# A change to a kernel

A Trainium2 kernel in raw Bass. Each change is traced through the code before it is run; then its result is given, and at the end why.

## The kernel

This version passes the check below. Parts that the changes do not touch are left out, as marked.

~~~python
from contextlib import ExitStack
import concourse.bass as bass
from concourse import mybir
ALU = mybir.AluOpType
ACT = mybir.ActivationFunctionType
AX = mybir.AxisListType
F32 = mybir.dt.float32
F32R = mybir.dt.float32r
I32 = mybir.dt.int32
P = 128
EPS = 1e-5
MAX_THRESHOLD = 0.25
ENGINES = 5
TINY = 1e-38
EXPERT_BANK = (3, 4, 5, 4)
class Graph:
    def __init__(self, n, half, par):
        self.n, self.half, self.par = n, half, par
    def plus(self, k):
        total = self.par + k
        return Graph(self.n + k, self.half + total // 2, total % 2)
def wait_from(eng, sem, value):
    if not (isinstance(value, int) and value <= 0):
        eng.wait_ge(sem, value)
def pairs_of_graphs(eng, body, first, last):
    with eng.Fori(first // 2, last // 2) as half:
        for par in range(2):
            body(Graph(half * 2 + par, half, par))
def split_product(pe, out, lhs, rhs, first, last):
    (lhs_hi, lhs_lo), (rhs_hi, rhs_lo) = lhs, rhs
    pe.matmul(out, lhs_lo, rhs_hi, start=first, stop=False)
    pe.matmul(out, lhs_hi, rhs_lo, start=False, stop=False)
    return pe.matmul(out, lhs_hi, rhs_hi, start=False, stop=last)
def build(nc, x, adj, nodemask, Wqk, Wv, W_gate, b_gate, W_thr, b_thr, W_exp, b_exp,
          W1, b1, W2, b2, W3, b3, moe_weights, moe_indices, moe_w1, moe_w2, out):
    B, N, D = x.shape
    A = Wqk.shape[1] // 2
    E = W_gate.shape[1]
    ME, _, F = moe_w1.shape
    T, TOP = moe_indices.shape
    KD = D // P
    KF = F // P
    TT = T // P
    SLOTS = 256
    HALVES = SLOTS // P
    TILES = (T * TOP + ME * (SLOTS - 1)) // SLOTS
    NG = TT * TOP
    MAXT = T * TOP // SLOTS
    INV = 1.0 / float(A) ** 0.5
    assert N == P and D == A == 2 * P and E == ME == 8
    xg = nc.dram_tensor("routed_x", [TILES * SLOTS, D], F32)
    yg = nc.dram_tensor("routed_y", [TILES * SLOTS, D], F32)
    ctx = ExitStack()
    with ctx:
        def sb(name, shape, dt=F32, stack=ctx):
            return stack.enter_context(nc.sbuf_tensor(name, shape, dt))
        sems = {}
        def sem(name):
            if name not in sems:
                sems[name] = ctx.enter_context(nc.semaphore(name))
            return sems[name]
        bank = [ctx.enter_context(nc.psum_tensor(f"bank{i}", [P, 512], F32)) for i in range(8)]
# ... lines 63 to 70 left out
        NGATE = E + 2
# ... lines 72 to 85 left out
        ends = [sb(f"ends{i}", [P, ME]) for i in range(2)]
        counts = sb("counts", [P, ME])
        ntiles = sb("ntiles", [P, ME])
        base = sb("base", [P, ME])
        steps_i = sb("steps_i", [P, MAXT], I32)
        steps_f = sb("steps_f", [P, MAXT])
        tiles_i = sb("tiles_i", [P, TILES], I32)
        tiles_f = sb("tiles_f", [P, TILES])
        slot_f = sb("slot_f", [P, NG])
        slot_i = sb("slot_i", [P, NG], I32)
        texp_f = sb("texp_f", [P, TILES])
        texp_i = sb("texp_i", [P, TILES], I32)
# ... lines 98 to 140 left out
        gwT = sb("gwT", [E, P])
        adjTs = [sb(f"adjTs{i}", [P, P]) for i in range(2)]
        sup = [sb(f"sup{i}", [P, D]) for i in range(3)]
        hid = [sb(f"hid{i}", [P, D]) for i in range(2)]
        hid_hi = [sb(f"hid_hi{i}", [P, D], F32R) for i in range(2)]
        hid_lo = [sb(f"hid_lo{i}", [P, D], F32R) for i in range(2)]
        sx = sb("sx", [P, D])
        sidx = sb("sidx", [P, TOP], I32)
        wmx = sb("wmx", [B, 1])
        wneg = sb("wneg", [B, 1])
        wrow = sb("wrow", [B, P])
        wsm = sb("wsm", [B, 1])
        wrc = sb("wrc", [B, 1])
        prow = sb("prow", [B, P])
        early = ExitStack()
        v_all = sb("v_all", [P, B * D], F32, early)
        adjT_all = sb("adjT_all", [P, B * P], F32, early)
        early.close()
        late = ExitStack()
        mx = sb("mx", [P, HALVES * D], F32, late)
        mxn = sb("mxn", [P, HALVES * D], F32, late)
# ... lines 162 to 169 stand in the diff
        facc = [sb(f"facc{i}", [P, D], F32, late) for i in range(2)]
        fo = [sb(f"fo{i}", [P, D], F32, late) for i in range(2)]
        late.close()
        setup = ExitStack()
        qkv_raw = sb("qkv_raw", [P, KD * (2 * A + D)], F32, setup)
        qkT = sb("qkT", [P, 2 * KD * D], F32, setup)
        gnn_raw = sb("gnn_raw", [P, 3 * KD * D], F32, setup)
        mv_f = sb("mv_f", [P, KD * 2 * D], F32, setup)
        onehot = sb("onehot", [P, ME * NG], F32, setup)
        scan = [sb(f"scan{i}", [P, ME * NG], F32, setup) for i in range(2)]
        ranks = sb("ranks", [P, ME * NG], F32, setup)
        cmp_n = sb("cmp_n", [P, ME * MAXT], F32, setup)
        cmp_t = sb("cmp_t", [P, TILES * ME], F32, setup)
        setup.close()
        mvh, mvl = (t[:, :].rearrange("p (k n) -> p k n", k=KD) for t in (mv_hi, mv_lo))
        gnh, gnl = (t[:, :].rearrange("p (l k n) -> p l k n", l=3, k=KD) for t in (gnn_hi, gnn_lo))
        HW = KD * F
        exh, exl = (wsplit[:, i * 2 * HW:(i + 1) * 2 * HW].rearrange("p (k n) -> p k n", k=KD) for i in range(2))
        m1h, m1l = (wsplit[:, i * HW:(i + 1) * HW].rearrange("p (k n) -> p k n", k=KD) for i in range(2))
        m2h, m2l = (wsplit[:, (2 + i) * HW:(3 + i) * HW].rearrange("p (k n) -> p k n", k=KF) for i in range(2))
        oh3 = onehot[:, :].rearrange("p (e g) -> p e g", e=ME)
        sc3 = [s[:, :].rearrange("p (e g) -> p e g", e=ME) for s in scan]
        rk3 = ranks[:, :].rearrange("p (e g) -> p e g", e=ME)
        block = ctx.enter_context(nc.Block())
# ... lines 194 to 199 stand in the diff
            eng.sem_inc(sem("passed"), 1)
        def norm_stats(dve, src, bufs, name, n):
            st, mean_var, _, _ = bufs
            step = sem(name + "_step")
            nc.vector.bn_stats(st[:, :], src).then_inc(step, 1)
            own_wait(dve, (step, n * 2 + 1))
            nc.vector.bn_aggr(mean_var[:, :], st[:, :]).then_inc(step, 1)
        def norm_rstd(pool, bufs, name, n):
            _, mean_var, veps, rs = bufs
            own_wait(pool, (sem(name + "_step"), n * 2 + 2))
            nc.gpsimd.tensor_scalar(veps[:, :], mean_var[:, 1:2], EPS, None, ALU.add).then_inc(
                sem(name + "_veps"), 1)
            pool.wait_ge(sem(name + "_veps"), n + 1)
            nc.gpsimd.tensor_tensor(rs[:, :], veps[:, :], minus_half[:, :], ALU.pow).then_inc(
                sem(name + "_rstd"), 1)
        def norm_apply(dve, src, dst, bufs, name, n):
            _, mean_var, _, rs = bufs
            dve.wait_ge(sem(name + "_rstd"), n + 1)
            nc.vector.tensor_scalar(dst, src, mean_var[:, 0:1], rs[:, 0:1], ALU.subtract, ALU.mult).then_inc(
                sem(name + "_normed"), 1)
        LNA, LNB = (stats, mv, veps, rstd), (statsb, mvb, vepsb, rstdb)
        @block.sync
        def _(sp):
# ... lines 223 to 250 left out
            for i in range(TILES * HALVES):
                sp.dma_start(xg[i * P:(i + 1) * P, :], zeros[:, :]).then_inc(sem("slots_zeroed"), 16)
            phase_end(sp, 1)
            def load1(g):
                wait_from(sp, sem("a_normed"), g.n - 1)
                sp.dma_start(xin[g.par][:, :], x[bass.ds(g.n, 1)].rearrange("o p d -> (o p) d")).then_inc(
                    sem(f"x_in{g.par}"), 16)
                wait_from(sp, sem("a_turned"), g.n - 1)
                sp.dma_start(adjin[g.par][:, :], adj[bass.ds(g.n, 1)].rearrange("o p d -> (o p) d")).then_inc(
# ... lines 260 to 262 left out
            pairs_of_graphs(sp, load1, 2, B)
            phase_end(sp, 2)
            def load2(g):
                wait_from(sp, sem("x1_ready"), g.n - 1)
                sp.dma_start(xin[g.par][:, :], x[bass.ds(g.n, 1)].rearrange("o p d -> (o p) d")).then_inc(
                    sem(f"x_in{g.par}"), 16)
            def store(g):
                sp.wait_ge(sem("x3_ready"), g.n + 1)
                sp.dma_start(out[bass.ds(g.n, 1)].rearrange("o p d -> (o p) d"), xo[g.par][:, :]).then_inc(
                    sem(f"x3_out{g.par}"), 16)
            def step(g):
                load2(g.plus(2))
                store(g.plus(-2))
            for n in range(4):
                load2(Graph(n, n // 2, n % 2))
            pairs_of_graphs(sp, step, 2, B - 2)
            for n in range(B - 2, B + 2):
                store(Graph(n - 2, n // 2 - 1, n % 2))
            for par in range(2):
                sp.wait_ge(sem(f"x3_out{par}"), 16 * (B // 2))
            phase_end(sp, 3)
            def load_rows(j):
                for h in range(HALVES):
                    wait_from(sp, sem(f"m{h}_normed"), j)
# ... lines 287 to 298 stand in the diff
                    sem("w2_in"), 16)
            def store_tile(j):
# ... lines 301 to 317 stand in the diff
            phase_end(sp, 4)
            def load3(g):
                wait_from(sp, sem("f1"), g.n - 1)
                sp.dma_start(fx[g.par][:, :], out[bass.ds(g.n, 1)].rearrange("o p d -> (o p) d")).then_inc(
                    sem(f"fx_in{g.par}"), 16)
            def store3(g):
                sp.wait_ge(sem("f2"), g.n + 1)
                sp.dma_start(out[bass.ds(g.n, 1)].rearrange("o p d -> (o p) d"), fo[g.par][:, :]).then_inc(
                    sem(f"fo_out{g.par}"), 16)
            def step3(g):
                load3(g)
                store3(g.plus(-2))
            for n in range(2):
                load3(Graph(n, 0, n))
            pairs_of_graphs(sp, step3, 2, TT)
            for n in range(TT, TT + 2):
                store3(Graph(n - 2, n // 2 - 1, n % 2))
            for par in range(2):
                sp.wait_ge(sem(f"fo_out{par}"), 16 * (TT // 2))
        @block.gpsimd
        def _(pool):
# ... lines 339 to 349 left out
            nc.gpsimd.iota(steps_i[:, :], pattern=[[SLOTS, MAXT]], base=0, channel_multiplier=0).then_inc(
                sem("iotas_set"), 1)
            nc.gpsimd.iota(tiles_i[:, :], pattern=[[1, TILES]], base=0, channel_multiplier=0).then_inc(
# ... lines 353 to 356 left out
            with pool.Fori(1, B) as n:
# ... lines 358 to 375 left out
            def step(g, a=True, nxt=True, nx2=True, b1=True, b2=True, routed=None):
                if nxt:
                    norm_rstd(pool, LNA, "c", g.n + 1)
                if b1:
                    add_b3(g.plus(-1))
                if nx2:
                    attend(g.plus(2))
                if b2:
                    split_hidden(1, g.plus(-2))
                if routed is not None:
                    (scatter if g.par else route)(routed)
                if b1:
                    split_hidden(0, g.plus(-1))
                if a:
                    norm_rstd(pool, LNB, "d", g.n)
            def route(c):
                own_wait(pool, (sem("scattered"), c * (16 * TOP)))
                pool.dma_start(sx[:, :], out[bass.ds(c, 1)].rearrange("o p d -> (o p) d")).then_inc(
                    sem("sx_in"), 16)
                nc.gpsimd.tensor_copy(sidx[:, :], slot_i[:, bass.ds(c * TOP, TOP)]).then_inc(sem("sidx_ready"), 1)
            def scatter(c):
                own_wait(pool, (sem("sx_in"), (c + 1) * 16), (sem("sidx_ready"), c + 1))
                for k in range(TOP):
                    nc.gpsimd.indirect_dma_start(
                        out=xg[:, :], out_offset=bass.IndirectOffsetOnAxis(ap=sidx[:, k:k + 1], axis=0),
# ... lines 401 to 405 left out
            step(Graph(0, 0, 0), b1=False, b2=False)
            step(Graph(1, 0, 1), b2=False)
            pairs_of_graphs(pool, step, 2, LEAD)
            for par in range(2):
                pool.wait_ge(sem(f"x3_out{par}"), 16 * (TT // 2))
            pool.wait_ge(sem("slots_zeroed"), 16 * TILES * HALVES)
            def routed_pair(half):
                g = Graph(half * 2, half, 0)
                step(g, routed=half - LEAD // 2)
                step(g.plus(1), routed=half - LEAD // 2)
            routed_pair(LEAD // 2)
            with pool.Fori(LEAD // 2 + 1, LEAD // 2 + TT) as half:
                routed_pair(half)
            pairs_of_graphs(pool, step, LEAD + 2 * TT, B - 2)
            step(Graph(B - 2, B // 2 - 1, 0), nx2=False)
            step(Graph(B - 1, B // 2 - 1, 1), nxt=False, nx2=False)
            step(Graph(B, B // 2, 0), a=False, nxt=False, nx2=False)
            step(Graph(B + 1, B // 2, 1), a=False, nxt=False, nx2=False, b1=False)
            pool.wait_ge(sem("scattered"), 16 * TOP * TT)
            phase_end(pool, 3)
# ... lines 426 to 446 stand in the diff
                nc.gpsimd.tensor_copy(sidx[:, :], slot_i[:, bass.ds(g.n * TOP, TOP)]).then_inc(
                    sem("gidx_ready"), 1)
                own_wait(pool, (sem("gidx_ready"), g.n + 1))
                for k in range(TOP):
                    nc.gpsimd.indirect_dma_start(
                        out=fy[g.par][k][:, :], out_offset=None, in_=yg[:, :],
                        in_offset=bass.IndirectOffsetOnAxis(ap=sidx[:, k:k + 1], axis=0)).then_inc(
                        sem(f"fy_in{g.par}"), 16)
                own_wait(pool, (sem(f"fy_in{g.par}"), (g.half + 1) * (16 * TOP)))
            for n in range(2):
                gather(Graph(n, 0, n))
            pairs_of_graphs(pool, gather, 2, TT)
        @block.scalar
        def _(act):
            def copy_const(dst, src, name):
                return nc.scalar.copy(dst, src).then_inc(sem(name), 1)
            act.wait_ge(sem("experts_in"), 16 * E)
            for i in range(2):
                copy_const(exh[:, i, :], wraw[:, i * 2 * P * 8:(i + 1) * 2 * P * 8], "experts_hi")
            act.wait_ge(sem("gnn_in"), 48)
# ... lines 467 to 472 left out
            def first(g):
# ... lines 474 to 476 left out
                nc.scalar.copy(adjT_all[:, bass.ds(g.n * P, P)], bank[2 + g.par][:, 0:P]).then_inc(
# ... lines 478 to 482 left out
            def second(g):
                act.wait_ge(sem("qv_done"), g.n + 1)
                nc.scalar.copy(v_all[:, bass.ds(g.n * D, D)], bank[4 + g.par][:, D:2 * D]).then_inc(
# ... lines 486 to 489 left out
            def both(g):
                first(g)
                second(g.plus(-1))
            first(Graph(0, 0, 0))
            both(Graph(1, 0, 1))
            pairs_of_graphs(act, both, 2, B)
# ... lines 496 to 506 left out
            def scale_v(g):
                wait_from(act, sem("x1_ready"), g.n)
                nc.scalar.activation(pv[:, :], v_all[:, bass.ds(g.n * D, D)], ACT.Copy,
                                     scale=p_all[:, bass.ds(g.n, 1)]).then_inc(sem("pv_ready"), 1)
            def take_adj(g):
                wait_from(act, sem("x3_summed"), g.n - 1)
                nc.scalar.copy(adjTs[g.par][:, :], adjT_all[:, bass.ds(g.n * P, P)]).then_inc(
# ... lines 514 to 522 left out
            def relu(l, g):
# ... lines 524 to 526 left out
                for dst in (hid_hi[l], hid[l]):
                    for c in range(KD):
                        last = nc.scalar.activation(dst[:, c * P:(c + 1) * P], bank[7][:, c * P:(c + 1) * P],
                                                    ACT.Relu, bias=b12[:, l * KD + c:l * KD + c + 1])
                last.then_inc(sem(f"hid{l}_ready"), 1)
# ... lines 532 to 542 left out
            def step(g, a=True, nxt=True, nx2=True, b1=True, b2=True):
                one, two = g.plus(-1), g.plus(-2)
                if b1:
                    take_adj(one)
                if a:
                    keep_gwT(g)
                if nx2:
                    scale_v(g.plus(2))
                if a:
                    keep_bias(g)
                if b2:
                    keep_sup(1, two)
                    relu(1, two)
                if b1:
                    hi_b(one)
                if nxt:
                    hi_a(g.plus(1))
                if b1:
                    keep_sup(0, one)
                if nxt:
                    gate_exp(g.plus(1))
                if b1:
                    relu(0, one)
                if b2:
                    keep_sup(2, two)
            act.wait_ge(sem("bias_in"), 64)
            act.wait_ge(sem("p_ready"), 1)
            scale_v(Graph(0, 0, 0))
            scale_v(Graph(1, 0, 1))
            hi_a(Graph(0, 0, 0))
            gate_exp(Graph(0, 0, 0))
            step(Graph(0, 0, 0), b1=False, b2=False)
            step(Graph(1, 0, 1), b2=False)
            pairs_of_graphs(act, step, 2, B - 2)
            step(Graph(B - 2, B // 2 - 1, 0), nx2=False)
            step(Graph(B - 1, B // 2 - 1, 1), nxt=False, nx2=False)
            step(Graph(B, B // 2, 0), a=False, nxt=False, nx2=False)
            step(Graph(B + 1, B // 2, 1), a=False, nxt=False, nx2=False, b1=False)
            phase_end(act, 3)
            def prepare(j):
                act.wait_ge(sem("m_turned"), j + 1)
                wait_from(act, sem("layer1_done"), 4 * j)
                nc.scalar.copy(mT_hi[:, :], bank[0][:, :]).then_inc(sem("m_hi"), 1)
# ... lines 586 to 597 stand in the diff
                    nc.scalar.activation(hf[q % 2][:, :], bank[2 + q][:, :], ACT.Gelu).then_inc(sem("gelu"), 1)
            def keep_y(j):
# ... lines 600 to 614 stand in the diff
        def _(dve):
            count = 0
            def step_done(ins):
                nonlocal count
                ins.then_inc(sem("routed"), 1)
                count += 1
                return count
            dve.wait_ge(sem("route_in"), 16)
            indices = step_done(nc.vector.tensor_copy(ri_f[:, :], ri_i[:, :]))
            dve.wait_ge(sem("iotas_set"), 2)
            step_done(nc.vector.tensor_copy(steps_f[:, :], steps_i[:, :]))
            iotas = step_done(nc.vector.tensor_copy(tiles_f[:, :], tiles_i[:, :]))
            dve.wait_ge(sem("routed"), indices)
            for e in range(ME):
                nc.vector.tensor_scalar(oh3[:, e, :], ri_f[:, :], float(e), None, ALU.is_equal).then_inc(
                    sem("onehot"), 1)
            dve.wait_ge(sem("totals_done"), 1)
            def running_sum(bufs, width):
                cur, shift = 0, 1
                while shift < width:
                    dve.wait_ge(sem("routed"), count)
# ... lines 636 to 642 left out
            step_done(nc.vector.tensor_copy(scan[0][:, :], bank[1][:, 0:ME * NG]))
            cur = running_sum(sc3, NG)
            step_done(nc.vector.tensor_copy(counts[:, :], sc3[cur][:, :, NG - 1]))
            dve.wait_ge(sem("routed"), step_done(nc.vector.tensor_tensor(
                ranks[:, :], scan[cur][:, :], bank[1][:, 0:ME * NG], ALU.subtract)))
            step_done(nc.vector.tensor_tensor(ranks[:, :], ranks[:, :], bank[1][:, ME * NG:2 * ME * NG], ALU.add))
            dve.wait_ge(sem("routed"), step_done(nc.vector.tensor_tensor(
                cmp_n[:, :].rearrange("p (e m) -> p e m", e=ME),
                counts[:, :].unsqueeze(2).broadcast_to([P, ME, MAXT]),
                steps_f[:, :].unsqueeze(1).broadcast_to([P, ME, MAXT]), ALU.is_gt)))
            dve.wait_ge(sem("routed"), step_done(nc.vector.tensor_reduce(
                ntiles[:, :], cmp_n[:, :].rearrange("p (e m) -> p e m", e=ME), AX.X, ALU.add)))
            step_done(nc.vector.tensor_copy(ends[0][:, :], ntiles[:, :]))
            cur = running_sum([t[:, :] for t in ends], ME)
            step_done(nc.vector.tensor_tensor(base[:, :], ends[cur][:, :], ntiles[:, :], ALU.subtract))
            dve.wait_ge(sem("routed"), step_done(nc.vector.tensor_tensor(
                cmp_t[:, :].rearrange("p (t e) -> p t e", e=ME),
                tiles_f[:, :].unsqueeze(2).broadcast_to([P, TILES, ME]),
                ends[cur][:, :].unsqueeze(1).broadcast_to([P, TILES, ME]), ALU.is_ge)))
            dve.wait_ge(sem("routed"), step_done(nc.vector.tensor_reduce(
                texp_f[:, :], cmp_t[:, :].rearrange("p (t e) -> p t e", e=ME), AX.X, ALU.add)))
            step_done(nc.vector.tensor_scalar(texp_i[:, :], texp_f[:, :], float(ME - 1), None, ALU.min))
            dve.wait_ge(sem("routed"), step_done(nc.vector.tensor_scalar(
                counts[:, :], base[:, :], float(SLOTS), None, ALU.mult)))
            for e in range(ME):
# ... lines 668 to 671 left out
            dve.wait_ge(sem("routed"), step_done(nc.vector.tensor_reduce(
                slot_f[:, :], scan[0][:, :].rearrange("p (e g) -> p g e", e=ME), AX.X, ALU.add)))
# ... lines 674 to 704 left out
            def norm_first(g):
                wait_from(dve, sem("adjTm_ready"), g.n - 1)
                nc.vector.tensor_copy(mcol[g.par][:, :], mask_all[:, bass.ds(g.n, 1)]).then_inc(
# ... lines 708 to 715 left out
            def dot(g):
# ... lines 717 to 723 left out
                nc.vector.tensor_scalar(w_all[:, bass.ds(g.n, 1)], wcol[g.par][:, :],
                                        mask_all[:, bass.ds(g.n, 1)], INV, ALU.mult, ALU.mult).then_inc(sem("w_kept"), 1)
            def both(g, ahead=2):
                low_first(g)
                if ahead >= 1:
                    norm_first(g.plus(1))
                if ahead >= 2:
                    stats_first(g.plus(2))
                if not isinstance(g.n, int) or g.n >= 2:
                    dot(g.plus(-2))
# ... lines 734 to 738 left out
            pairs_of_graphs(dve, both, 2, B - 2)
            both(Graph(B - 2, B // 2 - 1, 0), ahead=1)
            both(Graph(B - 1, B // 2 - 1, 1), ahead=0)
# ... lines 742 to 827 left out
            def step(g, a=True, nxt=True, b1=True, b2=True):
                one, two, new = g.plus(-1), g.plus(-2), g.plus(1)
                if nxt:
                    stats_a(new)
                if b1:
                    norm_b(one)
                if a:
                    combine(g, 0)
                if nxt:
                    norm_a(new)
                if a:
                    combine(g, 1)
                if b1:
                    low_b(one)
                if nxt:
                    low_a(new)
                if a:
                    combine(g, 2)
                if nxt:
                    gate_start(new)
                    gate_end(new)
                if a:
                    combine(g, 3)
                if b2:
                    finish(two)
                if a:
                    merge(g)
                    stats_b(g)
# ... lines 856 to 861 left out
            step(Graph(0, 0, 0), b1=False, b2=False)
            step(Graph(1, 0, 1), b2=False)
            pairs_of_graphs(dve, step, 2, B - 2)
            step(Graph(B - 2, B // 2 - 1, 0))
            step(Graph(B - 1, B // 2 - 1, 1), nxt=False)
            step(Graph(B, B // 2, 0), a=False, nxt=False)
            step(Graph(B + 1, B // 2, 1), a=False, nxt=False, b1=False)
            phase_end(dve, 3)
            def norm_rows(j):
                dve.wait_ge(sem("rows_in"), (j + 1) * 16)
                for h in range(HALVES):
                    norm_stats(dve, mx[:, h * D:(h + 1) * D], (LNA, LNB)[h], f"m{h}", j)
                wait_from(dve, sem("m_turned"), j)
                for h in range(HALVES):
                    norm_apply(dve, mx[:, h * D:(h + 1) * D], mxn[:, h * D:(h + 1) * D], (LNA, LNB)[h], f"m{h}", j)
            def prepare(j):
                dve.wait_ge(sem("m_hi"), j + 1)
                nc.vector.tensor_tensor(mT_lo[:, :], bank[0][:, :], mT_hi[:, :].bitcast(F32),
                                        ALU.subtract).then_inc(sem("m_split"), 1)
                for k in range(KD):
                    dve.wait_ge(sem("w1_hi"), j * 2 + (k + 1))
# ... lines 883 to 889 stand in the diff
                    last = nc.vector.tensor_tensor(wsplit[:, lo:lo + HW // 2],
# ... lines 891 to 913 stand in the diff
                dve.wait_ge(sem(f"fy_in{g.par}"), 16 * TOP * (g.half + 1))
                wait_from(dve, sem("f2"), g.n - 1)
                nc.vector.scalar_tensor_tensor(out=facc[g.par][:, :], in0=fy[g.par][0][:, :],
                                               scalar=rw[:, bass.ds(g.n * TOP, 1)], in1=fx[g.par][:, :],
                                               op0=ALU.mult, op1=ALU.add).then_inc(sem("f1"), 1)
                dve.wait_ge(sem("f1"), g.n + 1)
                wait_from(dve, sem(f"fo_out{g.par}"), g.half * 16)
                nc.vector.scalar_tensor_tensor(out=fo[g.par][:, :], in0=fy[g.par][1][:, :],
                                               scalar=rw[:, bass.ds(g.n * TOP + 1, 1)], in1=facc[g.par][:, :],
                                               op0=ALU.mult, op1=ALU.add).then_inc(sem("f2"), 1)
            dve.wait_ge(sem("route_w_in"), 16)
            for n in range(2):
                add(Graph(n, 0, n))
            pairs_of_graphs(dve, add, 2, TT)
        @block.tensor
        def _(pe):
            pe.wait_ge(sem("onehot"), ME)
            pe.wait_ge(sem("below_set"), 1)
            nc.tensor.matmul(bank[1][:, 0:ME * NG], ones[:, :], onehot[:, :], start=True, stop=True)
            nc.tensor.matmul(bank[1][:, ME * NG:2 * ME * NG], below[:, :], onehot[:, :], start=True,
                             stop=True).then_inc(sem("totals_done"), 1)
# ... lines 935 to 939 left out
            for c in range(2):
                for a in range(KD):
                    for k in range(KD):
                        src = qkv_raw[:, k * 2 * A + c * A + a * P:k * 2 * A + c * A + (a + 1) * P]
                        last = nc.tensor.transpose(bank[3 + c][:, a * D + k * P:a * D + (k + 1) * P], src,
                                                   ident[:, :])
                last.then_inc(sem("qk_turned"), 1)
            pe.wait_ge(sem("qkT_kept"), 2)
            for k in range(KD):
                for a in range(KD):
                    last = nc.tensor.matmul(bank[5][:, k * D:(k + 1) * D],
# ... lines 951 to 953 left out
            last.then_inc(sem("m_done"), 1)
# ... lines 955 to 965 left out
            def products(g):
                pe.wait_ge(sem("a_split"), g.n + 1)
                wait_from(pe, sem("w_dotted"), g.n - 1)
                for k in range(KD):
                    s = slice(k * P, (k + 1) * P)
                    last = split_product(nc.tensor, bank[4 + g.par][:, :],
                                         (xT_hi[g.par][:, s], xT_lo[g.par][:, s]), (mvh[:, k, :], mvl[:, k, :]),
                                         k == 0, k == KD - 1)
                last.then_inc(sem("qv_done"), 1)
# ... lines 975 to 978 left out
            def both(g):
                turn(g)
                products(g.plus(-1))
            turn(Graph(0, 0, 0))
            both(Graph(1, 0, 1))
            pairs_of_graphs(pe, both, 2, B)
# ... lines 985 to 990 left out
            def turn_a(g):
                pe.wait_ge(sem("c_normed"), g.n + 1)
                wait_from(pe, sem("c_split"), g.n)
                for k in range(KD):
                    last = nc.tensor.transpose(bank[0][:, k * P:(k + 1) * P], xn[0][:, k * P:(k + 1) * P],
                                               ident[:, :])
                last.then_inc(sem("c_turned"), 1)
            def turn_b(g):
                pe.wait_ge(sem("d_normed"), g.n + 1)
                wait_from(pe, sem("d_split"), g.n)
                for k in range(KD):
                    last = nc.tensor.transpose(bank[1][:, k * P:(k + 1) * P], xn[1][:, k * P:(k + 1) * P],
                                               ident[:, :])
                last.then_inc(sem("d_turned"), 1)
            def gate(g):
                pe.wait_ge(sem("c_split"), g.n + 1)
                wait_from(pe, sem("bias_kept"), g.n)
                for k in range(KD):
                    s, w = slice(k * P, (k + 1) * P), slice(k * NGATE, (k + 1) * NGATE)
                    last = split_product(nc.tensor, bank[2][:, 0:NGATE],
                                         (xT_hi[g.par][:, s], xT_lo[g.par][:, s]),
                                         (gate_hi[:, w], gate_lo[:, w]), k == 0, k == KD - 1)
                last.then_inc(sem("gate_done"), 1)
            def experts(g, c, k):
# ... lines 1015 to 1018 left out
                last = split_product(nc.tensor, bank[EXPERT_BANK[c]][:, :], (xT_hi[g.par][:, s], xT_lo[g.par][:, s]),
                                     (exh[:, k, c * 512:(c + 1) * 512], exl[:, k, c * 512:(c + 1) * 512]),
                                     k == 0, k == KD - 1)
                if k == KD - 1:
                    last.then_inc(sem("experts_done"), 1)
# ... lines 1024 to 1030 left out
            def support(l, g):
# ... lines 1032 to 1036 left out
                else:
                    nxt = g.n + 2
                    pe.wait_ge(sem("sup0_kept"), min(nxt, B) if isinstance(nxt, int) else nxt)
                hi, lo = (yT_hi, yT_lo) if l == 0 else (hid_hi[l - 1], hid_lo[l - 1])
                for k in range(KD):
                    s = slice(k * P, (k + 1) * P)
                    last = split_product(nc.tensor, bank[6][:, 0:D], (hi[:, s], lo[:, s]),
                                         (gnh[:, l, k, :], gnl[:, l, k, :]), k == 0, k == KD - 1)
                last.then_inc(sem(f"sup{l}_done"), 1)
            def aggregate(l, g):
# ... lines 1047 to 1053 left out
                for c in range(KD):
                    last = nc.tensor.matmul(bank[7][:, c * P:(c + 1) * P], sup[l][:, c * P:(c + 1) * P],
                                            adjTs[g.par][:, :], start=True, stop=True)
                last.then_inc(sem(f"agg{l}_done"), 1)
            def last_sum(g):
                pe.wait_ge(sem("sup2_kept"), g.n + 1)
                after = g.n + 2
                pe.wait_ge(sem("hid0_ready"), after if not isinstance(after, int) else min(after, B))
                nc.tensor.matmul(bank[7][:, 0:D], adjTs[g.par][:, :], sup[2][:, :], start=True,
                                 stop=True).then_inc(sem("x3_summed"), 1)
            def step(g, a=True, nxt=True, b1=True, b2=True):
                one, two, new = g.plus(-1), g.plus(-2), g.plus(1)
                if a:
                    experts(g, 0, 0)
                    turn_gw(g)
                    experts(g, 0, 1)
                    bias(g)
                if b2:
                    support(1, two)
                if a:
                    experts(g, 1, 0)
                if b2:
                    aggregate(1, two)
                if a:
                    experts(g, 1, 1)
                if b1:
                    turn_b(one)
                if nxt:
                    turn_a(new)
                if a:
                    experts(g, 2, 0)
                    experts(g, 2, 1)
                if b1:
                    support(0, one)
                if nxt:
                    gate(new)
                if b1:
                    aggregate(0, one)
                if b2:
                    support(2, two)
                if a:
                    experts(g, 3, 0)
                    experts(g, 3, 1)
                if b2:
                    last_sum(two)
# ... lines 1099 to 1102 left out
            pairs_of_graphs(pe, step, 2, B - 2)
            step(Graph(B - 2, B // 2 - 1, 0))
            step(Graph(B - 1, B // 2 - 1, 1), nxt=False)
            step(Graph(B, B // 2, 0), a=False, nxt=False)
            step(Graph(B + 1, B // 2, 1), a=False, nxt=False, b1=False)
            phase_end(pe, 3)
            def turn_tile(j):
                for h in range(HALVES):
                    pe.wait_ge(sem(f"m{h}_normed"), j + 1)
                wait_from(pe, sem("m_split"), j)
                for k in range(KD):
                    for h in range(HALVES):
                        last = nc.tensor.transpose(bank[0][:, k * SLOTS + h * P:k * SLOTS + (h + 1) * P],
                                                   mxn[:, h * D + k * P:h * D + (k + 1) * P], ident[:, :])
                last.then_inc(sem("m_turned"), 1)
            def layer1(j):
                pe.wait_ge(sem("m_split"), j + 1)
                pe.wait_ge(sem("w1_split"), j + 1)
                for q in range(KF // 2):
                    wait_from(pe, sem("gelu"), (j - 1) * 4 + (q + 1))
                    for m in (2 * q, 2 * q + 1):
                        for k in range(KD):
                            f, s = slice(m * P, (m + 1) * P), slice(k * SLOTS, (k + 1) * SLOTS)
                            last = split_product(nc.tensor, bank[2 + q][:, (m % 2) * SLOTS:(m % 2 + 1) * SLOTS],
# ... lines 1127 to 1133 stand in the diff
                    for m in range(KF):
# ... lines 1135 to 1150 stand in the diff
        'L1_gnn_W3', 'L1_gnn_b3', 'L1_ffn_expert_weights', 'L1_ffn_expert_indices', 'L1_ffn_w1', 'L1_ffn_w2']
_OUT = ((64, 128, 256), 'float32')
def kernel(**inputs):
    import numpy as _np
    import concourse.bacc as _bacc
    from concourse import mybir as _mybir
    from concourse.bass_utils import run_bass_kernel_spmd as _run
    nc = _bacc.Bacc("TRN2", target_bir_lowering=False, num_devices=1)
    arrays, args = {}, []
    for name in _INS:
        a = _np.ascontiguousarray(inputs[name])
        arrays[f"in_{name}_dram"] = a
        args.append(nc.dram_tensor(f"in_{name}_dram", a.shape, _mybir.dt.from_np(a.dtype), kind="ExternalInput").ap())
    shape, dtype = _OUT
    args.append(nc.dram_tensor("out_dram", shape, _mybir.dt.from_np(_np.dtype(dtype)), kind="ExternalOutput").ap())
    build(nc, *args)
    r = _run(nc, [arrays], core_ids=[0])
    return r.results[0]["out_dram"]
~~~

## The check

Each version is built for the chip and then run in the instruction-level simulator with its race detector on. The run must end, and the outputs must be finite and agree with the reference within bounds. A version can fail by a data race, a semaphore race, a deadlock, NaN or inf, wrong values, a read of memory that it has not written, or a refusal by the build. The simulator fills memory that was never written with NaN and refuses most reads of bytes that still belong to an earlier tile. The race detector takes semaphore waits and drains, with what follows from them, as order. Queue order serves between TensorE's matmuls and transposes, except in the row-tile case below; on another engine it does not order a compute instruction's write after an earlier compute instruction's read, whatever the distance. It also counts as data races, when nothing orders them, two engines on one PSUM bank and 32-partition quadrant, reads included; two matmuls from different row tiles of one tiling mode into one bank and quadrant; and two Pool instructions in which different Q7 cores both read or both write the same 16 partitions, the cores being counted from each operand's start partition. A wait on an engine's compute instruction covers its earlier compute instructions. Most reads of SBUF or PSUM bytes last written under another tensor's name are refused, padding included.

## Change 1, to the kernel above

~~~diff
--- before.py
+++ after.py
@@ -162,8 +162,8 @@
         mT_hi = sb("mT_hi", [P, KD * SLOTS], F32R, late)
         mT_lo = sb("mT_lo", [P, KD * SLOTS], F32R, late)
         hf = [sb(f"hf{i}", [P, 512], F32, late) for i in range(2)]
-        h_hi = sb("h_hi", [P, KF * SLOTS], F32R, late)
-        h_lo = sb("h_lo", [P, KF * SLOTS], F32R, late)
+        h_hi = [sb(f"h_hi{i}", [P, KF * SLOTS], F32R, late) for i in range(2)]
+        h_lo = [sb(f"h_lo{i}", [P, KF * SLOTS], F32R, late) for i in range(2)]
         my = sb("my", [P, HALVES * D], F32, late)
         fx = [sb(f"fx{i}", [P, D], F32, late) for i in range(2)]
         fy = [[sb(f"fy{i}_{k}", [P, D], F32, late) for k in range(TOP)] for i in range(2)]
@@ -194,6 +194,14 @@
         def phase_end(eng, k):
             eng.drain().then_inc(sem("phase_done"), 1)
             eng.wait_ge(sem("phase_done"), ENGINES * k)
+        def steps_of_tiles(eng, step):
+            last_pair = (TILES - 2) // 2 * 2
+            step(Graph(1, 0, 1))
+            pairs_of_graphs(eng, step, 2, last_pair)
+            for n in range(last_pair, TILES):
+                step(Graph(n, n // 2, n % 2))
+        def has_next(g, ahead):
+            return not isinstance(g.n, int) or g.n + ahead < TILES
         def own_wait(eng, *waits):
             for s, v in waits:
                 wait_from(eng, s, v)
@@ -287,12 +295,14 @@
                 sp.dma_start(mx[:, :].rearrange("p (h d) -> p h d", h=HALVES),
                              xg[bass.ds(j * SLOTS, SLOTS), :].rearrange("(h p) d -> p h d", p=P)).then_inc(
                     sem("rows_in"), 16)
-            def load_weights(j):
+            def load_w1(j):
                 e = sp.value_load(texp_i[0:1, bass.ds(j, 1)], min_val=0, max_val=ME - 1)
                 wait_from(sp, sem("w1_split"), j)
                 sp.dma_start(wraw[:, 0:HW].rearrange("p (k n) -> p k n", k=KD),
                              moe_w1[bass.ds(e, 1)].rearrange("o (k p) n -> p (o k) n", p=P)).then_inc(
                     sem("w1_in"), 16)
+            def load_w2(j):
+                e = sp.value_load(texp_i[0:1, bass.ds(j, 1)], min_val=0, max_val=ME - 1)
                 wait_from(sp, sem("w2_split"), j)
                 sp.dma_start(wraw[:, HW:2 * HW].rearrange("p (k n) -> p k n", k=KF),
                              moe_w2[bass.ds(e, 1)].rearrange("o (k p) n -> p (o k) n", p=P)).then_inc(
@@ -301,17 +311,21 @@
                 sp.wait_ge(sem("y_ready"), j + 1)
                 sp.dma_start(yg[bass.ds(j * SLOTS, SLOTS), :].rearrange("(h p) d -> p h d", p=P),
                              my[:, :].rearrange("p (h d) -> p h d", h=HALVES)).then_inc(sem("y_out"), 16)
+            def tile_step(g):
+                if has_next(g, 2):
+                    load_rows(g.n + 2)
+                if has_next(g, 1):
+                    load_w1(g.n + 1)
+                load_w2(g.n)
+                if not (isinstance(g.n, int) and g.n == 1):
+                    store_tile(g.n - 2)
             load_rows(0)
-            load_weights(0)
+            load_w1(0)
+            load_w2(0)
             load_rows(1)
-            load_weights(1)
+            load_w1(1)
             load_rows(2)
-            with sp.Fori(0, TILES - 3) as j:
-                store_tile(j)
-                load_weights(j + 2)
-                load_rows(j + 3)
-            store_tile(TILES - 3)
-            load_weights(TILES - 1)
+            steps_of_tiles(sp, tile_step)
             store_tile(TILES - 2)
             store_tile(TILES - 1)
             sp.wait_ge(sem("y_out"), 16 * TILES)
@@ -426,21 +440,22 @@
             def rstd_rows(j):
                 for h in range(HALVES):
                     norm_rstd(pool, (LNA, LNB)[h], f"m{h}", j)
-            def split_h(j):
+            def split_h(g):
+                wait_from(pool, sem("layer2_done"), g.n - 1)
                 for q in range(KF // 2):
-                    pool.wait_ge(sem("h_hi"), j * (KF // 2) + (q + 1))
-                    nc.gpsimd.tensor_tensor(h_lo[:, q * 512:(q + 1) * 512], hf[q % 2][:, :],
-                                            h_hi[:, q * 512:(q + 1) * 512].bitcast(F32),
+                    pool.wait_ge(sem("h_hi"), g.n * (KF // 2) + (q + 1))
+                    nc.gpsimd.tensor_tensor(h_lo[g.par][:, q * 512:(q + 1) * 512], hf[q % 2][:, :],
+                                            h_hi[g.par][:, q * 512:(q + 1) * 512].bitcast(F32),
                                             ALU.subtract).then_inc(sem("h_split"), 1)
+            def tile_step(g):
+                split_h(g)
+                if has_next(g, 2):
+                    rstd_rows(g.n + 2)
             rstd_rows(0)
             rstd_rows(1)
-            split_h(0)
+            split_h(Graph(0, 0, 0))
             rstd_rows(2)
-            with pool.Fori(1, TILES - 2) as j:
-                split_h(j)
-                rstd_rows(j + 2)
-            split_h(TILES - 2)
-            split_h(TILES - 1)
+            steps_of_tiles(pool, tile_step)
             phase_end(pool, 4)
             def gather(g):
                 own_wait(pool, (sem("f2"), g.n - 1))
@@ -586,12 +601,13 @@
                 act.wait_ge(sem("w1_in"), (j + 1) * 16)
                 for k in range(KD):
                     nc.scalar.copy(m1h[:, k, :], wraw[:, k * F:(k + 1) * F]).then_inc(sem("w1_hi"), 1)
-            def middle(j):
+            def split_w2(j):
                 wait_from(act, sem("layer2_done"), j)
                 act.wait_ge(sem("w2_in"), (j + 1) * 16)
                 for q in range(2):
                     nc.scalar.copy(wsplit[:, 2 * HW + q * HW // 2:2 * HW + (q + 1) * HW // 2],
                                    wraw[:, HW + q * HW // 2:HW + (q + 1) * HW // 2]).then_inc(sem("w2_hi"), 1)
+            def gelu(j):
                 for q in range(KF // 2):
                     act.wait_ge(sem("layer1_done"), j * 4 + (q + 1))
                     wait_from(act, sem("h_split"), j * 4 + (q - 1))
@@ -600,15 +616,19 @@
                 act.wait_ge(sem("layer2_done"), j + 1)
                 wait_from(act, sem("y_out"), j * 16)
                 nc.scalar.copy(my[:, :], bank[1][:, :]).then_inc(sem("y_ready"), 1)
+            def tile_step(g):
+                if not (isinstance(g.n, int) and g.n == 1):
+                    keep_y(g.n - 2)
+                split_w2(g.n - 1)
+                gelu(g.n)
+                if has_next(g, 1):
+                    prepare(g.n + 1)
             prepare(0)
-            middle(0)
+            gelu(0)
             prepare(1)
-            with act.Fori(1, TILES - 1) as j:
-                keep_y(j - 1)
-                middle(j)
-                prepare(j + 1)
+            steps_of_tiles(act, tile_step)
             keep_y(TILES - 2)
-            middle(TILES - 1)
+            split_w2(TILES - 1)
             keep_y(TILES - 1)
             phase_end(act, 4)
         @block.vector
@@ -883,7 +903,7 @@
                     last = nc.vector.tensor_tensor(m1l[:, k, :], wraw[:, k * F:(k + 1) * F],
                                                    m1h[:, k, :].bitcast(F32), ALU.subtract)
                 last.then_inc(sem("w1_split"), 1)
-            def middle(j):
+            def low_w2(j):
                 for q in range(2):
                     dve.wait_ge(sem("w2_hi"), j * 2 + (q + 1))
                     lo = 3 * HW + q * HW // 2
@@ -891,23 +911,27 @@
                                                    wraw[:, HW + q * HW // 2:HW + (q + 1) * HW // 2],
                                                    wsplit[:, lo - HW:lo - HW // 2].bitcast(F32), ALU.subtract)
                 last.then_inc(sem("w2_split"), 1)
+            def high_h(g):
+                wait_from(dve, sem("layer2_done"), g.n - 1)
                 for q in range(KF // 2):
-                    dve.wait_ge(sem("gelu"), j * 4 + (q + 1))
-                    nc.vector.tensor_copy(h_hi[:, q * 512:(q + 1) * 512], hf[q % 2][:, :]).then_inc(
+                    dve.wait_ge(sem("gelu"), g.n * 4 + (q + 1))
+                    nc.vector.tensor_copy(h_hi[g.par][:, q * 512:(q + 1) * 512], hf[q % 2][:, :]).then_inc(
                         sem("h_hi"), 1)
+            def tile_step(g):
+                low_w2(g.n - 1)
+                high_h(g)
+                if has_next(g, 1):
+                    prepare(g.n + 1)
+                if has_next(g, 2):
+                    norm_rows(g.n + 2)
             norm_rows(0)
             prepare(0)
             norm_rows(1)
-            middle(0)
+            high_h(Graph(0, 0, 0))
             prepare(1)
             norm_rows(2)
-            with dve.Fori(1, TILES - 2) as j:
-                middle(j)
-                prepare(j + 1)
-                norm_rows(j + 2)
-            middle(TILES - 2)
-            prepare(TILES - 1)
-            middle(TILES - 1)
+            steps_of_tiles(dve, tile_step)
+            low_w2(TILES - 1)
             phase_end(dve, 4)
             def add(g):
                 dve.wait_ge(sem(f"fx_in{g.par}"), (g.half + 1) * 16)
@@ -1127,7 +1151,8 @@
                                                  (m1h[:, k, f], m1l[:, k, f]), (mT_hi[:, s], mT_lo[:, s]),
                                                  k == 0, k == KD - 1)
                     last.then_inc(sem("layer1_done"), 1)
-            def layer2(j):
+            def layer2(g):
+                j = g.n
                 pe.wait_ge(sem("w2_split"), j + 1)
                 wait_from(pe, sem("y_ready"), j)
                 for h in range(HALVES):
@@ -1135,16 +1160,19 @@
                         if h == 0 and m % 2 == 0:
                             pe.wait_ge(sem("h_split"), j * 4 + (m // 2 + 1))
                         s = slice(m * SLOTS + h * P, m * SLOTS + (h + 1) * P)
-                        last = split_product(nc.tensor, bank[1][:, h * D:(h + 1) * D], (h_hi[:, s], h_lo[:, s]),
+                        last = split_product(nc.tensor, bank[1][:, h * D:(h + 1) * D], (h_hi[g.par][:, s], h_lo[g.par][:, s]),
                                              (m2h[:, m, :], m2l[:, m, :]), m == 0, m == KF - 1)
                 last.then_inc(sem("layer2_done"), 1)
+            def tile_step(g):
+                layer1(g.n)
+                if has_next(g, 1):
+                    turn_tile(g.n + 1)
+                layer2(g.plus(-1))
             turn_tile(0)
             layer1(0)
-            with pe.Fori(1, TILES) as j:
-                turn_tile(j)
-                layer2(j - 1)
-                layer1(j)
-            layer2(TILES - 1)
+            turn_tile(1)
+            steps_of_tiles(pe, tile_step)
+            layer2(Graph(TILES - 1, (TILES - 1) // 2, (TILES - 1) % 2))
             phase_end(pe, 4)
 _INS = ['x', 'adj', 'nodemask', 'L0_gnn_Wqk', 'L0_gnn_Wv', 'L0_ffn_W_gate', 'L0_ffn_b_gate', 'L0_ffn_W_thr',
         'L0_ffn_b_thr', 'L0_ffn_W_exp', 'L0_ffn_b_exp', 'L1_gnn_W1', 'L1_gnn_b1', 'L1_gnn_W2', 'L1_gnn_b2',
~~~

### Trace

1. Hunks in order.
 - SBUF: `h_hi` and `h_lo` become pairs.
 - Helpers: `steps_of_tiles` and `has_next` are added.
 - SP: `load_weights` splits into `load_w1` and `load_w2`, with a new order of loads and stores (`rows_in`, `w1_in`, `w2_in`, `y_out`).
 - Pool: `split_h(g)` gains a wait on `layer2_done` and indexes `h_lo[g.par]`, `h_hi[g.par]`.
 - ACT: `middle` becomes `split_w2` and `gelu`; `split_w2(n-1)` now stands in step n, after `keep_y(n-2)`.
 - DVE: `middle` becomes `low_w2` and `high_h(g)`.
 - PE: step n is now layer1(n), turn(n+1), layer2(n-1); the banks stay 0, 1 and 2 to 5.

2. Space. `j * 4` beside `KF // 2` gives KF = 8, so one h buffer is 8*256*4 = 8192 bytes and the growth is 16 KiB. The late stack was 2+2+2+2+4+16+2+2+4+2+2 = 40 KiB and becomes 56 KiB. The early stack holds `v_all` of 64*256*4 = 64 KiB and `adjT_all` of 32 KiB, 96 KiB in all, and is closed before late opens. Late stays beneath that peak. The phases separate the tenants through `phase_end`.

3. Loop bounds. `totals_done` is posted over `2*ME*NG` columns of one bank, so NG is at most 32. With TT = 16 and TOP = 2, TILES = (4096+2040)//256 = 23. Then `last_pair` = 20: step 1, pairs for n = 2..19, then 20, 21, 22. In the loop `has_next` is always true; the largest index is 19+2 = 21, below 23. In general `last_pair - 1 + 2` is at most TILES-1. At n = 21 the row load stops, at n = 22 `load_w1` stops too. Each tile is handled once: rows 0..2 before the loop and 3..22 inside; w1 0, 1, then 2..22; w2 0, then 1..22; stores 0..20 inside, 21 and 22 after.

4. Parity. `Graph(half*2, half, 0).plus(-1)` has total -1, so half-1 and par 1, with n one lower. `Graph(1,0,1).plus(-1)` is (0,0,0). The final layer2 uses 22 % 2 = 0, and DVE wrote tile 22 with par 0. Writer and reader always name the same buffer.

5. Can `h_hi[par]` be overwritten while read? `high_h(g)` waits `layer2_done` at g.n-1. For g = 2 that is 1, so layer2(0), the reader of buffer 0, has finished. Pool's read of the same buffer for tile 0 is older too: layer2(0) waited for `h_split` up to 4. For g = 19 the wait is 18, which is layer2(17). Pool's `h_lo` write has the same wait. Tiles 0 and 1 need none. First reads follow writes: Pool waits `h_hi` at g.n*4+(q+1), and PE waits `h_split` at j*4+(m//2+1). Both buffers are filled over all 2048 columns before the h = 1 pass.

6. Is `hf` safe with only two buffers? Write number i = 4j+q waits `h_split` at i-1, which is the split of write i-2. Tile 1, q = 0: the wait is 3, and the third split read `hf[0]`. DVE's copy is covered since Pool waited `h_hi`. The Pool operands are all SBUF, so the rule that GpSimd cannot touch PSUM, from the Trainium skill's "PSUM — Partial Sum Buffer", is not crossed.

7. The w2 half of `wraw` and `wsplit`. `load_w2(j)` waits `w2_split` >= j; DVE's last subtraction for j-1 posts it, after waiting `w2_hi`, so the ACT reads are past as well. `split_w2(j)` writes the m2h half after `layer2_done` >= j, so layer2(j-1) is done. DVE writes m2l only after `w2_hi`, which carries the same order. For w1, `load_w1(j)` waits `w1_split` >= j, and ACT prepare(j) waits `layer1_done` >= 4j before `mT_hi` and m1h are rewritten.

8. PSUM. Bank 0: turn(j) waits `m_split` >= j, posted after DVE's read, which followed ACT's read through `m_hi`. Bank 1: layer2(j) waits `y_ready` >= j, so keep_y(j-1) has read it. Banks 2 to 5: layer1(j) waits `gelu` at (j-1)*4+(q+1). Moving layer1 ahead of layer2 puts no pair on one bank. The second m of a bank clears the written bits of the first, but that group is already closed.

9. Row buffers and norm state. `load_rows(j)` waits both `m{h}_normed` >= j, so `mx` is free. norm_rows(j) starts after `rows_in`, which also places the stats write of j behind apply(j-1). `mxn` is rewritten after `m_turned` >= j. Pool's `veps` for j follows the step count 2j+2, hence apply(j-1) and the older rstd.

10. Do two DMAs share a count? The Trainium skill's "DMA: Bandwidth & Descriptors" warns that engine completions of a later DMA may fill an earlier count. `load_rows(j)` needs a normalisation that had already waited 16*j, `load_w1(j)` and `load_w2(j)` need splits that waited their counts, and `keep_y(j)` waits 16*j on `y_out` before store(j) can go. One DMA is in flight per semaphore.

11. Deadlock at the start. PE: turn 0, layer1 0, turn 1. Turn 1 needs `m_normed` 2, so DVE norm_rows(1), which needs rows 1 and Pool rstd 1; both precede anything that waits on gelu(0). ACT's gelu(0) at q = 2 waits `h_split` 1: Pool runs split_h(0) after rstd 1, and DVE runs high_h(0) after norm_rows(1). ACT prepare(1) needs turn 1 and w1(1), which waits `w1_split` 1. Rows 2 need `m_normed` 2. Nothing loops back.

12. Step 1. PE layer1(1) needs prepare(1) and gelu(0). turn(2) needs norm_rows(2) and `m_split` 2. layer2(0) needs `w2_split` 1: ACT split_w2(0) comes first in its step and DVE low_w2(0) first in its own. SP rows 3 need norm 2, w1(2) needs prepare(1), w2(1) needs low_w2(0). DVE prepare(2) waits ACT prepare(2), which waits turn(2), issued before layer2(0).

13. Middle step, n = 10. ACT keep_y(8) needs layer2(8) from PE step 9, and `y_out` 128, which is store(7) in SP step 9. Before it, SP issued w2(9), needing low_w2(8) of DVE step 9. ACT split_w2(9) needs layer2(8) and w2(9). PE layer2(9) needs `y_ready` 9, which is that keep_y(8), and low_w2(9); ACT does both before gelu(10). gelu(10) needs layer1(10), issued before layer2(9). DVE high_h(10) needs layer2(8) only. PE turn(11) needs norm_rows(11) from DVE step 9. Every edge points to an earlier step or an earlier place, so no cycle.

14. Tail. SP step 22 loads w2(22) after `w2_split` 22 and then stores 20. ACT: keep_y(21) needs `y_out` 336, met by store 20; split_w2(22) needs layer2(21); keep_y(22) needs `y_out` 352, met by store 21. DVE low_w2(22) feeds the last layer2. All reach `phase_end(…, 4)`.

15. Build. `value_load` now stands four times in a loop body on SP, each with the same bounds. `load_w2` reloads its own `e`, so w1(n+1) and w2(n) take the right experts. `texp_i` was written before phase 1 ended. The `half*2+par` expressions in waits and slices have the form that other loops use. Register use in the loop is the one thing that cannot be counted from these lines.

16. Weighing. No race, count error or cycle was found, and the arithmetic per tile is unchanged. The riskiest new access is DVE's write of `h_hi[g.par]` two tiles on, closed by `wait_from(dve, sem("layer2_done"), g.n - 1)`; next is the deferred w2 split, closed by `wait_from(act, sem("layer2_done"), j)`. The forecast is that the version passes.

Verdict before the run: it passes the check (chance of passing: 93 in 100).

### Result

The version passed the check.

## Why change 1 passed

A near version deadlocked:

~~~text
DeadlockException: Deadlock detected!
simulate(): machine quiescent with 7 timeline(s) still parked — deadlock:
  Core 0: DVE waits for SP, SP waits for DVE.
  The program has branches, so an instruction said to be still to come may never run.
  Core 0: DVE is stuck at I-2610 (BNStats, kernel.py:212): rows_in (Sem124) is 32 and must be >= 48. SP I-268 (DMACopy, kernel.py:295) would add 16, but comes 2 instructions after I-265, where SP is stuck; 1 more instruction would add to it.
[cut]
~~~

From that version to this one:

~~~diff
--- before.py
+++ after.py
@@ -296,5 +296,5 @@
                              xg[bass.ds(j * SLOTS, SLOTS), :].rearrange("(h p) d -> p h d", p=P)).then_inc(
                     sem("rows_in"), 16)
-            def load_weights(j):
+            def load_w1(j):
                 e = sp.value_load(texp_i[0:1, bass.ds(j, 1)], min_val=0, max_val=ME - 1)
                 wait_from(sp, sem("w1_split"), j)
@@ -302,4 +302,6 @@
                              moe_w1[bass.ds(e, 1)].rearrange("o (k p) n -> p (o k) n", p=P)).then_inc(
                     sem("w1_in"), 16)
+            def load_w2(j):
+                e = sp.value_load(texp_i[0:1, bass.ds(j, 1)], min_val=0, max_val=ME - 1)
                 wait_from(sp, sem("w2_split"), j)
                 sp.dma_start(wraw[:, HW:2 * HW].rearrange("p (k n) -> p k n", k=KF),
@@ -310,15 +312,19 @@
                 sp.dma_start(yg[bass.ds(j * SLOTS, SLOTS), :].rearrange("(h p) d -> p h d", p=P),
                              my[:, :].rearrange("p (h d) -> p h d", h=HALVES)).then_inc(sem("y_out"), 16)
+            def tile_step(g):
+                if has_next(g, 2):
+                    load_rows(g.n + 2)
+                if has_next(g, 1):
+                    load_w1(g.n + 1)
+                load_w2(g.n)
+                if not (isinstance(g.n, int) and g.n == 1):
+                    store_tile(g.n - 2)
             load_rows(0)
-            load_weights(0)
+            load_w1(0)
+            load_w2(0)
             load_rows(1)
-            load_weights(1)
+            load_w1(1)
             load_rows(2)
-            with sp.Fori(0, TILES - 3) as j:
-                store_tile(j)
-                load_weights(j + 2)
-                load_rows(j + 3)
-            store_tile(TILES - 3)
-            load_weights(TILES - 1)
+            steps_of_tiles(sp, tile_step)
             store_tile(TILES - 2)
             store_tile(TILES - 1)
~~~

The split of the w2 work was easiest to break on SP's queue. In this change DVE runs `norm_rows(2)` before `steps_of_tiles(dve, tile_step)`, and `low_w2(0)`, the first post to `w2_split`, stands inside step 1. `norm_rows(2)` waits `rows_in` >= 48, so SP must issue `load_rows(2)` before anything that waits `w2_split` >= 1. The new SP order does so: `load_w1(1)`, then `load_rows(2)`, and only later `load_w2(1)` in step 1. `load_w1(1)` waits `w1_split` >= 1, which DVE's `prepare(0)` posts earlier.

The near version kept `load_weights(1)`, both halves together, ahead of `load_rows(2)`. Its message shows DVE stuck with `rows_in` 32 where 48 is needed, and SP stuck at I-265, two instructions before the I-268 that would add 16. SP's wait is likely `wait_from(sp, sem("w2_split"), j)` with j = 1; the message says only that SP waits for DVE. DVE would post it in `low_w2(0)`, after `norm_rows(2)`, so neither can move.

The old kernel had the same SP order, but there DVE ran `middle(0)`, with its `w2_split` post, before `norm_rows(2)`. The rule comes from the code and the message: an engine blocked at a wait reaches none of its later instructions. Within the loop, rows and w1 also go before w2 and the store.

On a chip. No chip run of this version is shown, and a pass in the simulator leaves that open.

The trace in hindsight. The forecast was right. Steps 11 and 12 decided it, though neither says outright that `load_rows(2)` stands before `load_w2(1)`, the order the near version shows to be vital.

Step 13, "ACT does both before gelu(10)": ACT runs `keep_y(8)` and `split_w2(9)`; `low_w2(9)` is DVE's, placed before `high_h(10)`.
Step 13, "DVE high_h(10) needs layer2(8) only": it also waits `gelu` at 41 to 44. `gelu(10)` follows `split_w2(9)`, whose w2(9) needs `low_w2(8)` from DVE step 9, so no cycle results.

TT = 16, and with it TILES = 23, was a guess, since T is not printed; step 3's general bound holds without it. The result settles the register doubt of step 15 for this build.

To carry over. When one engine's work is moved to a later pipeline step, check in the prologue that each engine feeding it issues the loads needed before the moved post ahead of any wait on that post.
